# A change to a kernel

A Trainium2 kernel in raw Bass. Each change is traced through the code before it is run; then its result is given, and at the end why.

## The inputs

From the reference program:

~~~python
kernel_name = 'mk_dlrm_tower_d1_rec_r8_325c94'
~~~

The reference program's inputs, by name, type and shape:

~~~text
dense_ctx: float32 [2048, 16]
ids: int32 [2048, 40]
tbl_0: float32 [12500, 64]
tbl_1: float32 [1250, 64]
tbl_2: float32 [1250, 64]
tbl_3: float32 [125000, 64]
tbl_4: float32 [1250, 64]
tbl_5: float32 [12500, 64]
tbl_6: float32 [125000, 64]
tbl_7: float32 [1000, 64]
tbl_8: float32 [1000, 64]
tbl_9: float32 [125000, 64]
tbl_10: float32 [12500, 64]
tbl_11: float32 [1250, 64]
tbl_12: float32 [12500, 64]
tbl_13: float32 [1250, 64]
tbl_14: float32 [1000, 64]
tbl_15: float32 [1250, 64]
tbl_16: float32 [1250, 64]
tbl_17: float32 [1250, 64]
tbl_18: float32 [1250, 64]
tbl_19: float32 [1250, 64]
tbl_20: float32 [1000, 64]
tbl_21: float32 [1000, 64]
tbl_22: float32 [1250, 64]
tbl_23: float32 [1000, 64]
tbl_24: float32 [1250, 64]
tbl_25: float32 [12500, 64]
tbl_26: float32 [12500, 64]
tbl_27: float32 [1250, 64]
tbl_28: float32 [1250, 64]
tbl_29: float32 [12500, 64]
tbl_30: float32 [1250, 64]
tbl_31: float32 [1000, 64]
tbl_32: float32 [1000, 64]
tbl_33: float32 [1000, 64]
tbl_34: float32 [1000, 64]
tbl_35: float32 [1250, 64]
tbl_36: float32 [1250, 64]
tbl_37: float32 [1000, 64]
tbl_38: float32 [1000, 64]
tbl_39: float32 [1250, 64]
W_top1: float32 [796, 512]
b_top1: float32 [512]
W_top2: float32 [512, 256]
b_top2: float32 [256]
W_top3: float32 [256, 1]
L0_rec_W: float32 [780, 64, 64]
~~~

## The kernel

This version passes the check below.

~~~python
import concourse.bass as bass
import concourse.mybir as mybir
import numpy as np
from contextlib import ExitStack
B, F, D, DENSE = 2048, 40, 64, 16
N1, N2 = 512, 256
P128 = 128
SIZES = (512, 512, 512, 512)
GROUPS = len(SIZES)
GB = max(SIZES)
FIRST_ROW = [sum(SIZES[:_g]) for _g in range(GROUPS)]
TILES = [_s // P128 for _s in SIZES]
PAIRS = F // 2
JP = 4
J0 = PAIRS - JP
B_ROWS = 8
B_PAIRS = 2 * B_ROWS * 2 * JP
def row_items(k):
    last = J0 if k < B_ROWS else PAIRS
    out = [("b", k)] if k < B_ROWS else []
    out += [("a", k, jp) for jp in range(last - 1, k, -1)]
    return out + ([("d", k)] if k % 2 == 0 else [])
def group_units(g):
    out, owed = [], []
    for k in reversed(range(PAIRS)):
        items = row_items(k)
        if items and items[0][0] == "b":
            owed += [("b", k, t) for t in range(TILES[g])]
            items = items[1:]
        for n, item in enumerate(items):
            out.append(item)
            if owed and (n % 2 or k == 0):
                out.append(owed.pop(0))
    return out[:-6] + owed + out[-6:]
GROUP_UNITS = [group_units(_g) for _g in range(GROUPS)]
U0 = [sum(len(_u) for _u in GROUP_UNITS[:_g]) for _g in range(GROUPS + 1)]
UNITS = [(_g, _u) for _g in range(GROUPS) for _u in GROUP_UNITS[_g]]
TOTAL = len(UNITS)
A_AT = [_n for _n in range(TOTAL) if UNITS[_n][1][0] != "b"]
B_AT = [_n for _n in range(TOTAL) if UNITS[_n][1][0] == "b"]
A_INDEX = {_n: _a for _a, _n in enumerate(A_AT)}
B_INDEX = {_n: _b for _b, _n in enumerate(B_AT)}
A_ITEMS = [_u for _u in GROUP_UNITS[0] if _u[0] != "b"]
QUADS = len(A_ITEMS) // 2
PART = 32
PART_ENDS = (QUADS - 2 * PART, QUADS - PART, QUADS)
ZT = 2 * len(PART_ENDS) + 1
H2 = ZT - 3
DENSE_AT = ((24, 0), (56, 8))
B0 = [sum(B_ROWS * _t for _t in TILES[:_g]) for _g in range(GROUPS + 1)]
def z_part(q):
    part = sum(q >= end for end in PART_ENDS)
    return part, q - (PART_ENDS[part - 1] if part else 0)
def z_place(block, half):
    part, at = z_part(block // 4)
    return 32 * (block % 4) + at, 2 * part + half
def unit_pairs(item):
    k = item[1]
    if item[0] == "d":
        return [(0, 1, 2 * k, 2 * k + 1, False), (1, 0, 2 * k + 2, 2 * k + 3, True)]
    return [(b, h, 2 * k + b, 2 * item[2] + h, False) for b in range(2) for h in range(2)]
U_SLOTS, P_SLOTS, PB_SLOTS, STAGE_SLOTS = 3, 8, 2, 5
LAG = 3
MLP_STEPS = N1 // P128 + N2 // P128 + 1
W_COLS, WB_COLS = 2 * D, 2 * JP * D
CHUNK, W_SLOTS = 10 * W_COLS, 3
def w_layout():
    at, place = 0, {}
    for unit in GROUP_UNITS[0]:
        item = unit[:2] if unit[0] == "b" else unit
        if item in place:
            continue
        cols = WB_COLS if item[0] == "b" else W_COLS
        if at % CHUNK + cols > CHUNK:
            at += CHUNK - at % CHUNK
        place[item] = at
        at += cols
    return place, -(-at // CHUNK)
W_AT, W_LOADS = w_layout()
def w_of(n):
    g, unit = UNITS[n]
    at = W_AT[unit[:2] if unit[0] == "b" else unit]
    return g * W_LOADS + at // CHUNK, at % CHUNK
W_LAST = {}
for _n in range(TOTAL):
    W_LAST[w_of(_n)[0]] = _n
FIRST_USE = {}
for _n in range(TOTAL):
    _g, _u = UNITS[_n]
    FIRST_USE.setdefault((_g, _u[1]), _n)
    if _u[0] != "b":
        FIRST_USE.setdefault((_g, _u[2] if _u[0] == "a" else _u[1] + 1), _n)
def gathers(m):
    return 2 * TILES[m // PAIRS]
def stage_index(m):
    g, r = divmod(m, PAIRS)
    return g * (PAIRS - JP) + r - JP
def ring_count(m):
    g, r = divmod(m, PAIRS)
    if r < JP:
        return sum(gathers(x * PAIRS + r) for x in range(g + 1))
    return sum(gathers(x) for x in range(m + 1)
               if x % PAIRS >= JP and (stage_index(m) - stage_index(x)) % STAGE_SLOTS == 0)
RAMP_UNITS, PAIR_LEAD = 112, 8
def pace(m):
    return RAMP_UNITS + (m - PAIRS) * (TOTAL // GROUPS) // PAIRS
def gather_after(m, i):
    if m < PAIRS:
        return 0
    return pace(m) + (pace(m + 1) - pace(m)) * i // gathers(m)
def tr_at(m):
    g, r = divmod(m, PAIRS)
    first = FIRST_USE[g, PAIRS - 1 - r]
    if g == 0:
        return first - 0.5 + 0.01 * r if r < 9 else min(first - 4.5, 6.4 * m - 16)
    return min(pace(m) + PAIR_LEAD + 10.3, first - 1.5 + 0.01 * r)
def red_at(q):
    return min(A_AT[2 * q + 1] + LAG + 0.1, TOTAL - 0.4 + 0.0001 * q)
def ztr_at(g):
    return B_AT[B0[g + 1] - 1] + 5.2
def mlp_at(g, m):
    at = red_at((g + 1) * QUADS - 1)
    return at + 0.01 * (m + 1) if g == GROUPS - 1 else int(at) + (m + 1 + (m >= 4) + (m == 6)) * 4 + 0.6
def pe_order():
    steps = [(tr_at(m), ("tr", *divmod(m, PAIRS))) for m in range(GROUPS * PAIRS)]
    steps += [(n, ("main", UNITS[n][0], n)) for n in range(TOTAL)]
    steps += [(red_at(q), ("red", *divmod(q, QUADS))) for q in range(GROUPS * QUADS)]
    steps += [(ztr_at(g), ("ztr", g, 0)) for g in range(GROUPS)]
    steps += [(mlp_at(g, m), ("mlp", g, m)) for g in range(GROUPS) for m in range(MLP_STEPS)]
    return [s for _, s in sorted(steps, key=lambda x: x[0])]
PE_STEPS = pe_order()
U_USES = [s for s in PE_STEPS if s[0] != "red"]
U_AT = {s: k for k, s in enumerate(U_USES)}
def act_order():
    steps = [(tr_at(m) + 0.00001, ("v", *divmod(m, PAIRS))) for m in range(GROUPS * PAIRS)]
    steps += [(red_at(g * QUADS + end - 1) + 0.00001, ("z", g, p)) for g in range(GROUPS)
              for p, end in enumerate(PART_ENDS)]
    steps += [(ztr_at(g) + 0.00001, ("zb", g, 0)) for g in range(GROUPS)]
    steps += [(mlp_at(g, m) + 0.00001, ("mlp", g, m)) for g in range(GROUPS) for m in range(MLP_STEPS)]
    return [s for _, s in sorted(steps, key=lambda x: x[0])]
ACT_STEPS = act_order()
Z_STEPS = [s for s in ACT_STEPS if s[0] in ("z", "zb")]
Z_COUNT = {s: n + 1 for n, s in enumerate(Z_STEPS)}
def z_tiles(step):
    return (ZT - 1,) if step[0] == "zb" else (2 * step[2], 2 * step[2] + 1)
def build(nc, ids, tables, dense_t, w_units, w1, b1, w2, b2, w3, y):
    fp32, i32 = mybir.dt.float32, mybir.dt.int32
    ALU = mybir.AluOpType
    ACT = mybir.ActivationFunctionType
    AX = mybir.AxisListType
    ctx = ExitStack()
    with ctx:
        def sb(name, shape, dt=fp32):
            return ctx.enter_context(nc.sbuf_tensor(name, shape, dt))
        def sem(name):
            return ctx.enter_context(nc.semaphore(name))
        V = sb("V", [P128, 2, PAIRS, GB])
        VN = sb("VN", [P128, 2, GB // P128, WB_COLS])
        wf = sb("wf", [P128, W_SLOTS, CHUNK])
        P = sb("P", [P128, P_SLOTS, 2, GB])
        PB = sb("PB", [P128, PB_SLOTS, 2, WB_COLS])
        zB = sb("zB", [P128, GB // P128, B_PAIRS])
        z = sb("z", [P128, ZT, GB])
        w1s = sb("w1s", [P128, ZT, N1])
        w2s = sb("w2s", [P128, N1 // P128, N2])
        w3s = sb("w3s", [P128, N2 // P128])
        b1s = sb("b1s", [P128, N1 // P128])
        b2s = sb("b2s", [P128, N2 // P128])
        h1 = sb("h1", [P128, N1 // P128, GB])
        stage = sb("stage", [P128, STAGE_SLOTS, GB // P128, P128])
        idx = sb("idx", [P128, B // P128, F], i32)
        ident = sb("ident", [P128, P128])
        sel = sb("sel", [P128, 63])
        Ups = ctx.enter_context(nc.psum_tensor("Ups", [P128, U_SLOTS, 2, 512], fp32))
        Zps = ctx.enter_context(nc.psum_tensor("Zps", [P128, 2, 512], fp32))
        idx_loaded = sem("idx_loaded")
        consts_loaded = sem("consts_loaded")
        ident_zeroed = sem("ident_zeroed")
        ident_ready = sem("ident_ready")
        sel_zeroed = sem("sel_zeroed")
        sel_ready = sem("sel_ready")
        gathered = [sem(f"gathered{n}") for n in range(STAGE_SLOTS)]
        natural = [sem(f"natural{n}") for n in range(JP)]
        wf_loaded = [sem(f"wf_loaded{n}") for n in range(W_SLOTS)]
        dense_loaded = sem("dense_loaded")
        tr_done = sem("tr_done")
        main_done = sem("main_done")
        red_done = sem("red_done")
        ztr_done = sem("ztr_done")
        mlp_done = sem("mlp_done")
        mul_done = sem("mul_done")
        b_done = sem("b_done")
        v_done = sem("v_done")
        z_done = sem("z_done")
        mlp_out = sem("mlp_out")
        y_written = sem("y_written")
        block = ctx.enter_context(nc.Block())
        def wait(eng, s, value):
            if value > 0:
                eng.wait_ge(s, value)
        def natural_rows(m, t):
            g, r = divmod(m, PAIRS)
            if r < JP:
                at = P128 * (JP - 1 - r)
                return VN[:, g % 2, t, at:at + P128]
            return stage[:, stage_index(m) % STAGE_SLOTS, t, :]
        def landed(m):
            r = m % PAIRS
            return natural[r] if r < JP else gathered[stage_index(m) % STAGE_SLOTS]
        @block.sync
        def _(sp):
            sp.dma_start(idx[:, :, :], ids).then_inc(idx_loaded, 16)
            for c in range(GROUPS * W_LOADS):
                if c == W_SLOTS:
                    for dst, src in (
                        (w1s[:, :, :], w1),
                        (w2s[:, :, :], w2.rearrange("(k p) n -> p k n", p=P128)),
                        (w3s[:, :], w3),
                        (b1s[:, :], b1),
                        (b2s[:, :], b2),
                    ):
                        sp.dma_start(dst, src).then_inc(consts_loaded, 16)
                if c >= W_SLOTS:
                    sp.wait_ge(main_done, W_LAST[c - W_SLOTS] + 1)
                x = c % W_LOADS
                sp.dma_start(wf[:, c % W_SLOTS, :], w_units[:, x * CHUNK:(x + 1) * CHUNK]
                             ).then_inc(wf_loaded[c % W_SLOTS], 16)
            sp.wait_ge(y_written, 16 * GROUPS)
        @block.gpsimd
        def _(pool):
            pool.memset(ident[:, :], 0.0).then_inc(ident_zeroed, 1)
            pool.wait_ge(ident_zeroed, 1)
            pool.affine_select(out=ident[:, :], in_=ident[:, :], compare_op=ALU.not_equal, fill=1.0, base=0,
                               pattern=[[-1, P128]], channel_multiplier=1).then_inc(ident_ready, 1)
            pool.wait_ge(idx_loaded, 16)
            for m in range(GROUPS * PAIRS):
                g, r = divmod(m, PAIRS)
                if r == 0 and g > 1:
                    pool.wait_ge(mul_done, U0[g - 1])
                if r >= JP and stage_index(m) >= STAGE_SLOTS:
                    before = stage_index(m) - STAGE_SLOTS
                    pool.wait_ge(tr_done, before // (PAIRS - JP) * PAIRS + before % (PAIRS - JP) + JP + 1)
                for t in range(TILES[g]):
                    for f in range(2):
                        wait(pool, mul_done, gather_after(m, 2 * t + f))
                        field = 2 * (PAIRS - 1 - r) + f
                        pool.indirect_dma_start(
                            out=natural_rows(m, t)[:, D * f:D * f + D], out_offset=None, in_=tables[field][:, :],
                            in_offset=bass.IndirectOffsetOnAxis(
                                ap=idx[:, FIRST_ROW[g] // P128 + t, field:field + 1], axis=0),
                        ).then_inc(landed(m), 16)
        @block.scalar
        def _(act):
            for step in ACT_STEPS:
                kind, g, x = step
                rows = SIZES[g]
                if kind == "v":
                    slot = U_AT[("tr", g, x)] % U_SLOTS
                    act.wait_ge(tr_done, g * PAIRS + x + 1)
                    if g > 1:
                        act.wait_ge(mul_done, U0[g - 1])
                    act.copy(V[:, g % 2, PAIRS - 1 - x, :rows], Ups[:, slot, 0, :rows]).then_inc(v_done, 1)
                elif kind == "z":
                    act.wait_ge(red_done, g * QUADS + PART_ENDS[x])
                    if g:
                        act.wait_ge(mlp_done, (g - 1) * MLP_STEPS + 4)
                    if g and 2 * x == H2:
                        act.wait_ge(y_written, 16 * g)
                    act.copy(z[:, 2 * x:2 * x + 2, :rows], Zps[:, :, :rows]).then_inc(z_done, 1)
                    if x == 0:
                        act.wait_ge(z_done, Z_COUNT[step])
                        for at, n in DENSE_AT:
                            act.dma_start(z[at:at + 8, 0, :rows], dense_t[n:n + 8, FIRST_ROW[g]:FIRST_ROW[g] + rows]
                                          ).then_inc(dense_loaded, 16)
                elif kind == "zb":
                    slot = U_AT[("ztr", g, 0)] % U_SLOTS
                    act.wait_ge(ztr_done, g + 1)
                    if g:
                        act.wait_ge(mlp_done, (g - 1) * MLP_STEPS + 4)
                    act.copy(z[:, ZT - 1, :rows], Ups[:, slot, 0, :rows]).then_inc(z_done, 1)
                else:
                    slot = U_AT[("mlp", g, x)] % U_SLOTS
                    out = Ups[:, slot, 0, :rows]
                    if g == 0 and x == 0:
                        act.wait_ge(consts_loaded, 16 * 5)
                    act.wait_ge(mlp_done, g * MLP_STEPS + x + 1)
                    if x < 4:
                        act.activation(h1[:, x, :rows], out, ACT.Relu, bias=b1s[:, x:x + 1]).then_inc(mlp_out, 1)
                    elif x < 6:
                        act.activation(z[:, H2 + x - 4, :rows], out, ACT.Relu, bias=b2s[:, x - 4:x - 3]
                                       ).then_inc(mlp_out, 1)
                    else:
                        act.copy(z[0:1, H2, :rows], out[0:1, :]).then_inc(mlp_out, 1)
                        act.wait_ge(mlp_out, (g + 1) * MLP_STEPS)
                        act.dma_start(y[FIRST_ROW[g]:FIRST_ROW[g] + rows, :].rearrange("n o -> o n"), z[0:1, H2, :rows]
                                      ).then_inc(y_written, 16)
        @block.vector
        def _(dve):
            dve.memset(sel[:, :], 0.0).then_inc(sel_zeroed, 1)
            dve.wait_ge(sel_zeroed, 1)
            dve.memset(sel[:, 31:32], 1.0).then_inc(sel_ready, 1)
            def row_sums(n):
                g, (_, k, t) = UNITS[n]
                i = B_INDEX[n]
                at = 4 * JP * (B_ROWS - 1 - k)
                dve.wait_ge(mul_done, n + 1)
                wait(dve, ztr_done, g)
                dve.tensor_reduce(zB[:, t, at:at + 4 * JP],
                                  PB[:, i % PB_SLOTS, :, :].rearrange("p b (j e) -> p (b j) e", e=D), AX.X, ALU.add
                                  ).then_inc(b_done, 1)
            owed = None
            for n in range(TOTAL):
                g, unit = UNITS[n]
                rows, slot, k = SIZES[g], U_AT[("main", g, n)] % U_SLOTS, unit[1]
                dve.wait_ge(main_done, n + 1)
                if unit[0] == "b":
                    wait(dve, b_done, B_INDEX[n] - PB_SLOTS + 1)
                    v = VN[:, g % 2, unit[2]:unit[2] + 1, :].to_broadcast([P128, 2, WB_COLS])
                    dve.tensor_tensor(PB[:, B_INDEX[n] % PB_SLOTS, :, :], Ups[:, slot, :, :], v, ALU.mult
                                      ).then_inc(mul_done, 1)
                else:
                    if unit[0] == "d":
                        v = V[:, g % 2, k:k + 2, :rows]
                    else:
                        v = V[:, g % 2, unit[2]:unit[2] + 1, :rows].to_broadcast([P128, 2, rows])
                    wait(dve, red_done, (A_INDEX[n] - P_SLOTS) // 2 + 1)
                    dve.tensor_tensor(P[:, A_INDEX[n] % P_SLOTS, :, :rows], Ups[:, slot, :, :rows], v, ALU.mult
                                      ).then_inc(mul_done, 1)
                if owed is not None:
                    row_sums(owed)
                owed = n if unit[0] == "b" else None
        @block.tensor
        def _(pe):
            pe.wait_ge(ident_ready, 1)
            pe.wait_ge(sel_ready, 1)
            def wait_slot(step):
                at = U_AT[step] - U_SLOTS
                if at < 0:
                    return
                kind, g, x = U_USES[at]
                if kind == "main":
                    pe.wait_ge(mul_done, x + 1)
                elif kind == "tr":
                    pe.wait_ge(v_done, g * PAIRS + x + 1)
                elif kind == "ztr":
                    pe.wait_ge(z_done, Z_COUNT[("zb", g, 0)])
                else:
                    pe.wait_ge(mlp_out, g * MLP_STEPS + x + 1)
            for step in PE_STEPS:
                kind, g, x = step
                size = SIZES[g]
                if kind != "red":
                    wait_slot(step)
                    slot = U_AT[step] % U_SLOTS
                if kind == "tr":
                    m = g * PAIRS + x
                    pe.wait_ge(landed(m), 16 * ring_count(m))
                    for t in range(TILES[g]):
                        last = pe.transpose(Ups[:, slot, 0, P128 * t:P128 * (t + 1)], natural_rows(m, t), ident[:, :])
                    last.then_inc(tr_done, 1)
                elif kind == "main":
                    unit = UNITS[x][1]
                    k = unit[1]
                    c, at = w_of(x)
                    pe.wait_ge(wf_loaded[c % W_SLOTS], 16 * (c // W_SLOTS + 1))
                    pe.wait_ge(v_done, g * PAIRS + PAIRS - k)
                    for strip in range(4):
                        out = slice(32 * strip, 32 * strip + 32)
                        for b in range(2):
                            rows = slice(D * b, D * b + D)
                            if unit[0] == "b":
                                r0 = P128 * unit[2] + 32 * strip
                                last = pe.matmul(Ups[out, slot, b, :], V[rows, g % 2, k, r0:r0 + 32],
                                                 wf[rows, c % W_SLOTS, at:at + WB_COLS], start=True, stop=True)
                            else:
                                field = k + 1 if unit[0] == "d" and b else k
                                last = pe.matmul(Ups[out, slot, b, :size],
                                                 wf[rows, c % W_SLOTS, at + 32 * strip:at + 32 * strip + 32],
                                                 V[rows, g % 2, field, :size], start=True, stop=True)
                    last.then_inc(main_done, 1)
                elif kind == "red":
                    part, at = z_part(x)
                    second = A_AT[2 * (g * QUADS + x) + 1]
                    pe.wait_ge(mul_done, second + 1)
                    if at == 0:
                        copied = ("z", g, part - 1) if part else ("z", g - 1, len(PART_ENDS) - 1)
                        wait(pe, z_done, Z_COUNT.get(copied, 0))
                    for strip in range(4):
                        a = 2 * (g * QUADS + x) + strip // 2
                        out = slice(32 * strip, 32 * strip + 32)
                        for h in range(2):
                            rows = slice(D * h, D * h + D)
                            last = pe.matmul(Zps[out, h, :size], sel[rows, 31 - at:63 - at],
                                             P[rows, a % P_SLOTS, strip % 2, :size],
                                             start=at == 0, stop=x + 1 == PART_ENDS[part])
                    last.then_inc(red_done, 1)
                elif kind == "ztr":
                    pe.wait_ge(b_done, B0[g + 1])
                    for t in range(TILES[g]):
                        last = pe.transpose(Ups[:, slot, 0, P128 * t:P128 * (t + 1)], zB[:, t, :], ident[:, :])
                    last.then_inc(ztr_done, 1)
                elif x < 4:
                    if x == 0:
                        pe.wait_ge(consts_loaded, 16 * 5)
                        pe.wait_ge(dense_loaded, 16 * len(DENSE_AT) * (g + 1))
                    ready = [s for s in Z_STEPS if s[1] == g]
                    tiles = [(s, k) for s in ready for k in z_tiles(s)]
                    for n, (s, k) in enumerate(tiles):
                        if x == 0:
                            pe.wait_ge(z_done, Z_COUNT[s])
                        last = pe.matmul(Ups[:, slot, 0, :size], w1s[:, k, P128 * x:P128 * (x + 1)], z[:, k, :size],
                                         start=n == 0, stop=n == ZT - 1)
                    last.then_inc(mlp_done, 1)
                elif x < 6:
                    for k in range(4):
                        if x == 4:
                            pe.wait_ge(mlp_out, g * MLP_STEPS + k + 1)
                        last = pe.matmul(Ups[:, slot, 0, :size], w2s[:, k, P128 * (x - 4):P128 * (x - 3)],
                                         h1[:, k, :size], start=k == 0, stop=k == 3)
                    last.then_inc(mlp_done, 1)
                else:
                    for k in range(2):
                        pe.wait_ge(mlp_out, g * MLP_STEPS + 5 + k)
                        last = pe.matmul(Ups[0:1, slot, 0, :size], w3s[:, k:k + 1], z[:, H2 + k, :size],
                                         start=k == 0, stop=k == 1)
                    last.then_inc(mlp_done, 1)
def kernel(**inputs):
    import concourse.bacc as bacc
    from concourse.bass_utils import run_bass_kernel_spmd
    W = np.asarray(inputs["L0_rec_W"])
    W1 = np.asarray(inputs["W_top1"])
    first = {}
    for i in range(F):
        first[i] = sum(F - 1 - a for a in range(i)) - i - 1
    wu = np.zeros((2, D, W_LOADS * CHUNK), W.dtype)
    w1 = np.zeros((P128, ZT, N1), W1.dtype)
    for n, item in enumerate(A_ITEMS):
        for block, half, i, j, turned in unit_pairs(item):
            at = W_AT[item] + D * half
            wu[block, :, at:at + D] = W[first[i] + j].T if turned else W[first[i] + j]
            row, tile = z_place(2 * n + block, half)
            w1[row, tile] = W1[first[i] + j]
    for k in range(B_ROWS):
        for b in range(2):
            for j in range(2 * JP):
                pair = first[2 * k + b] + 2 * J0 + j
                at = W_AT["b", k] + D * j
                wu[b, :, at:at + D] = W[pair]
                w1[4 * JP * (B_ROWS - 1 - k) + 2 * JP * b + j, ZT - 1] = W1[pair]
    pairs = F * (F - 1) // 2
    for at, n in DENSE_AT:
        w1[at:at + 8, 0] = W1[pairs + n:pairs + n + 8]
    arrays = {
        "ids": np.ascontiguousarray(np.asarray(inputs["ids"]).reshape(B // P128, P128, F).transpose(1, 0, 2)),
        "dense_t": np.ascontiguousarray(np.asarray(inputs["dense_ctx"]).T),
        "w_units": wu.reshape(P128, W_LOADS * CHUNK),
        "w1": w1,
        "b1": np.ascontiguousarray(np.asarray(inputs["b_top1"]).reshape(-1, P128).T),
        "w2": np.ascontiguousarray(inputs["W_top2"]),
        "b2": np.ascontiguousarray(np.asarray(inputs["b_top2"]).reshape(-1, P128).T),
        "w3": np.ascontiguousarray(np.asarray(inputs["W_top3"]).reshape(-1, P128).T),
    }
    for f in range(F):
        arrays[f"tbl_{f}"] = np.ascontiguousarray(inputs[f"tbl_{f}"])
    nc = bacc.Bacc("TRN2", target_bir_lowering=False, num_devices=1)
    t = {k: nc.dram_tensor(k, a.shape, mybir.dt.from_np(a.dtype), kind="ExternalInput").ap()
         for k, a in arrays.items()}
    y = nc.dram_tensor("y", [B, 1], mybir.dt.float32, kind="ExternalOutput").ap()
    build(nc, t["ids"], [t[f"tbl_{f}"] for f in range(F)], t["dense_t"], t["w_units"], t["w1"], t["b1"],
          t["w2"], t["b2"], t["w3"], y)
    r = run_bass_kernel_spmd(nc, [arrays], core_ids=[0])
    return r.results[0]["y"]
~~~

## The check

Each version is built for the chip and then run in the instruction-level simulator with its race detector on. The run must end, and the outputs must be finite and agree with the reference within bounds. A version can fail by a data race, a semaphore race, a deadlock, NaN or inf, wrong values, a read of memory that it has not written, or a refusal by the build. The simulator fills memory that was never written with NaN and refuses most reads of bytes that still belong to an earlier tile. The race detector takes semaphore waits and drains, with what follows from them, as order. Queue order serves between TensorE's matmuls and transposes, except in the row-tile case below; on another engine it does not order a compute instruction's write after an earlier compute instruction's read, whatever the distance. It also counts as data races, when nothing orders them, two engines on one PSUM bank and 32-partition quadrant, reads included; two matmuls from different row tiles of one tiling mode into one bank and quadrant; and two Pool instructions in which different Q7 cores both read or both write the same 16 partitions, the cores being counted from each operand's start partition. A wait on an engine's compute instruction covers its earlier compute instructions. Most reads of SBUF or PSUM bytes last written under another tensor's name are refused, padding included.

## Change 1, to the kernel above

~~~diff
--- before.py
+++ after.py
@@ -13,7 +13,7 @@
 PAIRS = F // 2
 JP = 4
 J0 = PAIRS - JP
-B_ROWS = 8
+B_ROWS = 16
 B_PAIRS = 2 * B_ROWS * 2 * JP
 def row_items(k):
     last = J0 if k < B_ROWS else PAIRS
@@ -21,17 +21,20 @@
     out += [("a", k, jp) for jp in range(last - 1, k, -1)]
     return out + ([("d", k)] if k % 2 == 0 else [])
 def group_units(g):
-    out, owed = [], []
+    out, owed, due = [], [], 0
     for k in reversed(range(PAIRS)):
         items = row_items(k)
         if items and items[0][0] == "b":
             owed += [("b", k, t) for t in range(TILES[g])]
             items = items[1:]
-        for n, item in enumerate(items):
+        for item in items:
             out.append(item)
-            if owed and (n % 2 or k == 0):
+            due = min(due + (1 if g == 0 else 0.52), 1)
+            if owed and due == 1:
                 out.append(owed.pop(0))
-    return out[:-6] + owed + out[-6:]
+                due = 0
+    tail = [u for u in out if u[0] != "b"][-8:]
+    return [u for u in out if u not in tail] + owed + tail
 GROUP_UNITS = [group_units(_g) for _g in range(GROUPS)]
 U0 = [sum(len(_u) for _u in GROUP_UNITS[:_g]) for _g in range(GROUPS + 1)]
 UNITS = [(_g, _u) for _g in range(GROUPS) for _u in GROUP_UNITS[_g]]
@@ -45,28 +48,37 @@
 PART = 32
 PART_ENDS = (QUADS - 2 * PART, QUADS - PART, QUADS)
 ZT = 2 * len(PART_ENDS) + 1
-H2 = ZT - 3
-DENSE_AT = ((24, 0), (56, 8))
+ZB_TILE = ZT - 2
+H2 = ZB_TILE - 2
+DENSE_ROW = 16
 B0 = [sum(B_ROWS * _t for _t in TILES[:_g]) for _g in range(GROUPS + 1)]
 def z_part(q):
     part = sum(q >= end for end in PART_ENDS)
     return part, q - (PART_ENDS[part - 1] if part else 0)
 def z_place(block, half):
     part, at = z_part(block // 4)
-    return 32 * (block % 4) + at, 2 * part + half
+    if part == 0:
+        return 32 * (block % 4) + at + PART_ENDS[0] * half, 0
+    return 32 * (block % 4) + at, 2 * part - 1 + half
 def unit_pairs(item):
     k = item[1]
     if item[0] == "d":
         return [(0, 1, 2 * k, 2 * k + 1, False), (1, 0, 2 * k + 2, 2 * k + 3, True)]
     return [(b, h, 2 * k + b, 2 * item[2] + h, False) for b in range(2) for h in range(2)]
-U_SLOTS, P_SLOTS, PB_SLOTS, STAGE_SLOTS = 3, 8, 2, 5
+def on_act(i):
+    return i % 3 != 2
+def act_sums(i):
+    return sum(on_act(x) for x in range(i))
+def v_slot(g, k):
+    return 2 * J0 + k - J0 if k >= J0 else g % 2 * J0 + k
+U_SLOTS, P_SLOTS, PB_SLOTS, STAGE_SLOTS = 3, 8, 3, 4
 LAG = 3
 MLP_STEPS = N1 // P128 + N2 // P128 + 1
 W_COLS, WB_COLS = 2 * D, 2 * JP * D
 CHUNK, W_SLOTS = 10 * W_COLS, 3
-def w_layout():
+def w_layout(g):
     at, place = 0, {}
-    for unit in GROUP_UNITS[0]:
+    for unit in GROUP_UNITS[g]:
         item = unit[:2] if unit[0] == "b" else unit
         if item in place:
             continue
@@ -76,14 +88,18 @@
         place[item] = at
         at += cols
     return place, -(-at // CHUNK)
-W_AT, W_LOADS = w_layout()
+W_PLACES = [w_layout(_g) for _g in range(min(GROUPS, 2))]
+W_LOADS = [W_PLACES[min(_g, 1)][1] for _g in range(GROUPS)]
+CHUNKS = [(_g, _x) for _g in range(GROUPS) for _x in range(W_LOADS[_g])]
+W_SETS = [0, W_LOADS[0], W_LOADS[0] + W_LOADS[1]]
 def w_of(n):
     g, unit = UNITS[n]
-    at = W_AT[unit[:2] if unit[0] == "b" else unit]
-    return g * W_LOADS + at // CHUNK, at % CHUNK
+    at = W_PLACES[min(g, 1)][0][unit[:2] if unit[0] == "b" else unit]
+    return sum(W_LOADS[:g]) + at // CHUNK, at % CHUNK
 W_LAST = {}
 for _n in range(TOTAL):
     W_LAST[w_of(_n)[0]] = _n
+J_LAST = [max(_n for _n in range(TOTAL) if UNITS[_n][0] == _g and UNITS[_n][1][1] >= J0) for _g in range(GROUPS)]
 FIRST_USE = {}
 for _n in range(TOTAL):
     _g, _u = UNITS[_n]
@@ -117,7 +133,7 @@
 def red_at(q):
     return min(A_AT[2 * q + 1] + LAG + 0.1, TOTAL - 0.4 + 0.0001 * q)
 def ztr_at(g):
-    return B_AT[B0[g + 1] - 1] + 5.2
+    return B_AT[B0[g + 1] - 1] + 7.2
 def mlp_at(g, m):
     at = red_at((g + 1) * QUADS - 1)
     return at + 0.01 * (m + 1) if g == GROUPS - 1 else int(at) + (m + 1 + (m >= 4) + (m == 6)) * 4 + 0.6
@@ -132,17 +148,22 @@
 U_USES = [s for s in PE_STEPS if s[0] != "red"]
 U_AT = {s: k for k, s in enumerate(U_USES)}
 def act_order():
-    steps = [(tr_at(m) + 0.00001, ("v", *divmod(m, PAIRS))) for m in range(GROUPS * PAIRS)]
+    steps = [(tr_at(m) + 0.3, ("v", *divmod(m, PAIRS))) for m in range(GROUPS * PAIRS)]
     steps += [(red_at(g * QUADS + end - 1) + 0.00001, ("z", g, p)) for g in range(GROUPS)
-              for p, end in enumerate(PART_ENDS)]
+              for p, end in enumerate(PART_ENDS) if p]
+    steps += [(red_at(g * QUADS + PART_ENDS[0] - 1) + 0.00001, ("z0", g, 0)) for g in range(GROUPS)]
+    steps += [(B_AT[i] + 1.5 + 0.2 * j, ("sum", i, j)) for i in range(len(B_AT)) if on_act(i) for j in range(4 * JP)]
     steps += [(ztr_at(g) + 0.00001, ("zb", g, 0)) for g in range(GROUPS)]
     steps += [(mlp_at(g, m) + 0.00001, ("mlp", g, m)) for g in range(GROUPS) for m in range(MLP_STEPS)]
     return [s for _, s in sorted(steps, key=lambda x: x[0])]
 ACT_STEPS = act_order()
 Z_STEPS = [s for s in ACT_STEPS if s[0] in ("z", "zb")]
 Z_COUNT = {s: n + 1 for n, s in enumerate(Z_STEPS)}
+Z0_BEFORE = {A_AT[2 * (_g * QUADS + PART_ENDS[0]) - 1] + LAG + 2: _g for _g in range(GROUPS)}
+def z0_tile(g):
+    return ZT if g % 2 else 0
 def z_tiles(step):
-    return (ZT - 1,) if step[0] == "zb" else (2 * step[2], 2 * step[2] + 1)
+    return (ZB_TILE, ZB_TILE + 1) if step[0] == "zb" else (2 * step[2] - 1, 2 * step[2])
 def build(nc, ids, tables, dense_t, w_units, w1, b1, w2, b2, w3, y):
     fp32, i32 = mybir.dt.float32, mybir.dt.int32
     ALU = mybir.AluOpType
@@ -154,13 +175,13 @@
             return ctx.enter_context(nc.sbuf_tensor(name, shape, dt))
         def sem(name):
             return ctx.enter_context(nc.semaphore(name))
-        V = sb("V", [P128, 2, PAIRS, GB])
+        V = sb("V", [P128, 2 * J0 + JP, GB])
         VN = sb("VN", [P128, 2, GB // P128, WB_COLS])
         wf = sb("wf", [P128, W_SLOTS, CHUNK])
         P = sb("P", [P128, P_SLOTS, 2, GB])
         PB = sb("PB", [P128, PB_SLOTS, 2, WB_COLS])
         zB = sb("zB", [P128, GB // P128, B_PAIRS])
-        z = sb("z", [P128, ZT, GB])
+        z = sb("z", [P128, ZT + 1, GB])
         w1s = sb("w1s", [P128, ZT, N1])
         w2s = sb("w2s", [P128, N1 // P128, N2])
         w3s = sb("w3s", [P128, N2 // P128])
@@ -189,7 +210,10 @@
         ztr_done = sem("ztr_done")
         mlp_done = sem("mlp_done")
         mul_done = sem("mul_done")
-        b_done = sem("b_done")
+        sums_act = sem("sums_act")
+        sums_dve = sem("sums_dve")
+        z0_copied = sem("z0_copied")
+        z0_done = sem("z0_done")
         v_done = sem("v_done")
         z_done = sem("z_done")
         mlp_out = sem("mlp_out")
@@ -210,7 +234,7 @@
         @block.sync
         def _(sp):
             sp.dma_start(idx[:, :, :], ids).then_inc(idx_loaded, 16)
-            for c in range(GROUPS * W_LOADS):
+            for c, (group, load) in enumerate(CHUNKS):
                 if c == W_SLOTS:
                     for dst, src in (
                         (w1s[:, :, :], w1),
@@ -222,7 +246,12 @@
                         sp.dma_start(dst, src).then_inc(consts_loaded, 16)
                 if c >= W_SLOTS:
                     sp.wait_ge(main_done, W_LAST[c - W_SLOTS] + 1)
-                x = c % W_LOADS
+                for g in range(GROUPS):
+                    if c == w_of(J_LAST[g])[0] + 4:
+                        sp.wait_ge(z0_done, g + 1)
+                        sp.dma_start(z[DENSE_ROW:DENSE_ROW + DENSE, z0_tile(g), :SIZES[g]],
+                                     dense_t[:, FIRST_ROW[g]:FIRST_ROW[g] + SIZES[g]]).then_inc(dense_loaded, 16)
+                x = W_SETS[min(group, 1)] + load
                 sp.dma_start(wf[:, c % W_SLOTS, :], w_units[:, x * CHUNK:(x + 1) * CHUNK]
                              ).then_inc(wf_loaded[c % W_SLOTS], 16)
             sp.wait_ge(y_written, 16 * GROUPS)
@@ -253,31 +282,45 @@
         def _(act):
             for step in ACT_STEPS:
                 kind, g, x = step
+                if kind == "sum":
+                    n = B_AT[g]
+                    (group, (_, k, t)), (b, j) = UNITS[n], divmod(x, 2 * JP)
+                    at = 4 * JP * (B_ROWS - 1 - k) + x
+                    if x == 0:
+                        act.wait_ge(mul_done, n + 1)
+                        wait(act, ztr_done, group)
+                    p = PB[:, g % PB_SLOTS, b, D * j:D * j + D]
+                    last = act.activation(p, p, ACT.Copy, accum_out=zB[:, t, at:at + 1])
+                    if x == 4 * JP - 1:
+                        last.then_inc(sums_act, 1)
+                    continue
                 rows = SIZES[g]
                 if kind == "v":
                     slot = U_AT[("tr", g, x)] % U_SLOTS
                     act.wait_ge(tr_done, g * PAIRS + x + 1)
+                    if x < JP and g:
+                        act.wait_ge(mul_done, J_LAST[g - 1] + 1)
+                    if x >= JP and g > 1:
+                        act.wait_ge(mul_done, U0[g - 1])
+                    act.copy(V[:, v_slot(g, PAIRS - 1 - x), :rows], Ups[:, slot, 0, :rows]).then_inc(v_done, 1)
+                elif kind == "z0":
+                    act.wait_ge(red_done, g * QUADS + PART_ENDS[0])
                     if g > 1:
-                        act.wait_ge(mul_done, U0[g - 1])
-                    act.copy(V[:, g % 2, PAIRS - 1 - x, :rows], Ups[:, slot, 0, :rows]).then_inc(v_done, 1)
+                        act.wait_ge(mlp_done, (g - 2) * MLP_STEPS + 4)
+                    act.copy(z[:, z0_tile(g), :rows], Zps[:, 0, :rows]).then_inc(z0_copied, 1)
                 elif kind == "z":
                     act.wait_ge(red_done, g * QUADS + PART_ENDS[x])
                     if g:
                         act.wait_ge(mlp_done, (g - 1) * MLP_STEPS + 4)
-                    if g and 2 * x == H2:
+                    if g and 2 * x - 1 == H2:
                         act.wait_ge(y_written, 16 * g)
-                    act.copy(z[:, 2 * x:2 * x + 2, :rows], Zps[:, :, :rows]).then_inc(z_done, 1)
-                    if x == 0:
-                        act.wait_ge(z_done, Z_COUNT[step])
-                        for at, n in DENSE_AT:
-                            act.dma_start(z[at:at + 8, 0, :rows], dense_t[n:n + 8, FIRST_ROW[g]:FIRST_ROW[g] + rows]
-                                          ).then_inc(dense_loaded, 16)
+                    act.copy(z[:, 2 * x - 1:2 * x + 1, :rows], Zps[:, :, :rows]).then_inc(z_done, 1)
                 elif kind == "zb":
                     slot = U_AT[("ztr", g, 0)] % U_SLOTS
                     act.wait_ge(ztr_done, g + 1)
                     if g:
                         act.wait_ge(mlp_done, (g - 1) * MLP_STEPS + 4)
-                    act.copy(z[:, ZT - 1, :rows], Ups[:, slot, 0, :rows]).then_inc(z_done, 1)
+                    act.copy(z[:, ZB_TILE:ZB_TILE + 2, :rows], Ups[:, slot, :, :rows]).then_inc(z_done, 1)
                 else:
                     slot = U_AT[("mlp", g, x)] % U_SLOTS
                     out = Ups[:, slot, 0, :rows]
@@ -307,28 +350,38 @@
                 wait(dve, ztr_done, g)
                 dve.tensor_reduce(zB[:, t, at:at + 4 * JP],
                                   PB[:, i % PB_SLOTS, :, :].rearrange("p b (j e) -> p (b j) e", e=D), AX.X, ALU.add
-                                  ).then_inc(b_done, 1)
+                                  ).then_inc(sums_dve, 1)
             owed = None
             for n in range(TOTAL):
                 g, unit = UNITS[n]
                 rows, slot, k = SIZES[g], U_AT[("main", g, n)] % U_SLOTS, unit[1]
                 dve.wait_ge(main_done, n + 1)
                 if unit[0] == "b":
-                    wait(dve, b_done, B_INDEX[n] - PB_SLOTS + 1)
+                    i = B_INDEX[n] - PB_SLOTS
+                    if i >= 0 and on_act(i):
+                        dve.wait_ge(sums_act, act_sums(i + 1))
+                    elif i >= 0:
+                        dve.wait_ge(sums_dve, i + 1 - act_sums(i + 1))
                     v = VN[:, g % 2, unit[2]:unit[2] + 1, :].to_broadcast([P128, 2, WB_COLS])
                     dve.tensor_tensor(PB[:, B_INDEX[n] % PB_SLOTS, :, :], Ups[:, slot, :, :], v, ALU.mult
                                       ).then_inc(mul_done, 1)
                 else:
                     if unit[0] == "d":
-                        v = V[:, g % 2, k:k + 2, :rows]
+                        v = V[:, v_slot(g, k):v_slot(g, k) + 2, :rows]
                     else:
-                        v = V[:, g % 2, unit[2]:unit[2] + 1, :rows].to_broadcast([P128, 2, rows])
+                        jp = v_slot(g, unit[2])
+                        v = V[:, jp:jp + 1, :rows].to_broadcast([P128, 2, rows])
                     wait(dve, red_done, (A_INDEX[n] - P_SLOTS) // 2 + 1)
                     dve.tensor_tensor(P[:, A_INDEX[n] % P_SLOTS, :, :rows], Ups[:, slot, :, :rows], v, ALU.mult
                                       ).then_inc(mul_done, 1)
                 if owed is not None:
                     row_sums(owed)
-                owed = n if unit[0] == "b" else None
+                owed = n if unit[0] == "b" and not on_act(B_INDEX[n]) else None
+                if n in Z0_BEFORE:
+                    g = Z0_BEFORE[n]
+                    z0 = z[:, z0_tile(g), :SIZES[g]]
+                    dve.wait_ge(z0_copied, g + 1)
+                    dve.tensor_tensor(z0, Zps[:, 1, :SIZES[g]], z0, ALU.add).then_inc(z0_done, 1)
         @block.tensor
         def _(pe):
             pe.wait_ge(ident_ready, 1)
@@ -370,45 +423,52 @@
                             rows = slice(D * b, D * b + D)
                             if unit[0] == "b":
                                 r0 = P128 * unit[2] + 32 * strip
-                                last = pe.matmul(Ups[out, slot, b, :], V[rows, g % 2, k, r0:r0 + 32],
+                                last = pe.matmul(Ups[out, slot, b, :], V[rows, v_slot(g, k), r0:r0 + 32],
                                                  wf[rows, c % W_SLOTS, at:at + WB_COLS], start=True, stop=True)
                             else:
                                 field = k + 1 if unit[0] == "d" and b else k
                                 last = pe.matmul(Ups[out, slot, b, :size],
                                                  wf[rows, c % W_SLOTS, at + 32 * strip:at + 32 * strip + 32],
-                                                 V[rows, g % 2, field, :size], start=True, stop=True)
+                                                 V[rows, v_slot(g, field), :size], start=True, stop=True)
                     last.then_inc(main_done, 1)
                 elif kind == "red":
                     part, at = z_part(x)
                     second = A_AT[2 * (g * QUADS + x) + 1]
                     pe.wait_ge(mul_done, second + 1)
                     if at == 0:
-                        copied = ("z", g, part - 1) if part else ("z", g - 1, len(PART_ENDS) - 1)
-                        wait(pe, z_done, Z_COUNT.get(copied, 0))
+                        if part == 1:
+                            pe.wait_ge(z0_done, g + 1)
+                        else:
+                            copied = ("z", g, part - 1) if part else ("z", g - 1, len(PART_ENDS) - 1)
+                            wait(pe, z_done, Z_COUNT.get(copied, 0))
                     for strip in range(4):
                         a = 2 * (g * QUADS + x) + strip // 2
                         out = slice(32 * strip, 32 * strip + 32)
                         for h in range(2):
                             rows = slice(D * h, D * h + D)
-                            last = pe.matmul(Zps[out, h, :size], sel[rows, 31 - at:63 - at],
+                            to = at if part else at + PART_ENDS[0] * h
+                            last = pe.matmul(Zps[out, h, :size], sel[rows, 31 - to:63 - to],
                                              P[rows, a % P_SLOTS, strip % 2, :size],
                                              start=at == 0, stop=x + 1 == PART_ENDS[part])
                     last.then_inc(red_done, 1)
                 elif kind == "ztr":
-                    pe.wait_ge(b_done, B0[g + 1])
-                    for t in range(TILES[g]):
-                        last = pe.transpose(Ups[:, slot, 0, P128 * t:P128 * (t + 1)], zB[:, t, :], ident[:, :])
+                    pe.wait_ge(sums_act, act_sums(B0[g + 1]))
+                    pe.wait_ge(sums_dve, B0[g + 1] - act_sums(B0[g + 1]))
+                    for h in range(2):
+                        for t in range(TILES[g]):
+                            last = pe.transpose(Ups[:, slot, h, P128 * t:P128 * (t + 1)],
+                                                zB[:, t, P128 * h:P128 * (h + 1)], ident[:, :])
                     last.then_inc(ztr_done, 1)
                 elif x < 4:
                     if x == 0:
                         pe.wait_ge(consts_loaded, 16 * 5)
-                        pe.wait_ge(dense_loaded, 16 * len(DENSE_AT) * (g + 1))
+                        pe.wait_ge(dense_loaded, 16 * (g + 1))
                     ready = [s for s in Z_STEPS if s[1] == g]
-                    tiles = [(s, k) for s in ready for k in z_tiles(s)]
+                    tiles = [(None, z0_tile(g))] + [(s, k) for s in ready for k in z_tiles(s)]
                     for n, (s, k) in enumerate(tiles):
-                        if x == 0:
+                        if x == 0 and s:
                             pe.wait_ge(z_done, Z_COUNT[s])
-                        last = pe.matmul(Ups[:, slot, 0, :size], w1s[:, k, P128 * x:P128 * (x + 1)], z[:, k, :size],
+                        last = pe.matmul(Ups[:, slot, 0, :size], w1s[:, k % ZT, P128 * x:P128 * (x + 1)], z[:, k, :size],
                                          start=n == 0, stop=n == ZT - 1)
                     last.then_inc(mlp_done, 1)
                 elif x < 6:
@@ -432,28 +492,34 @@
     first = {}
     for i in range(F):
         first[i] = sum(F - 1 - a for a in range(i)) - i - 1
-    wu = np.zeros((2, D, W_LOADS * CHUNK), W.dtype)
+    wu = np.zeros((2, D, W_SETS[-1] * CHUNK), W.dtype)
     w1 = np.zeros((P128, ZT, N1), W1.dtype)
+    for g, (places, _) in enumerate(W_PLACES):
+        for item, at in places.items():
+            at += W_SETS[g] * CHUNK
+            if item[0] == "b":
+                for b in range(2):
+                    for j in range(2 * JP):
+                        wu[b, :, at + D * j:at + D * j + D] = W[first[2 * item[1] + b] + 2 * J0 + j]
+            else:
+                for block, half, i, j, turned in unit_pairs(item):
+                    w = W[first[i] + j]
+                    wu[block, :, at + D * half:at + D * half + D] = w.T if turned else w
     for n, item in enumerate(A_ITEMS):
-        for block, half, i, j, turned in unit_pairs(item):
-            at = W_AT[item] + D * half
-            wu[block, :, at:at + D] = W[first[i] + j].T if turned else W[first[i] + j]
+        for block, half, i, j, _ in unit_pairs(item):
             row, tile = z_place(2 * n + block, half)
             w1[row, tile] = W1[first[i] + j]
     for k in range(B_ROWS):
         for b in range(2):
             for j in range(2 * JP):
-                pair = first[2 * k + b] + 2 * J0 + j
-                at = W_AT["b", k] + D * j
-                wu[b, :, at:at + D] = W[pair]
-                w1[4 * JP * (B_ROWS - 1 - k) + 2 * JP * b + j, ZT - 1] = W1[pair]
+                at = 4 * JP * (B_ROWS - 1 - k) + 2 * JP * b + j
+                w1[at % P128, ZB_TILE + at // P128] = W1[first[2 * k + b] + 2 * J0 + j]
     pairs = F * (F - 1) // 2
-    for at, n in DENSE_AT:
-        w1[at:at + 8, 0] = W1[pairs + n:pairs + n + 8]
+    w1[DENSE_ROW:DENSE_ROW + DENSE, 0] = W1[pairs:]
     arrays = {
         "ids": np.ascontiguousarray(np.asarray(inputs["ids"]).reshape(B // P128, P128, F).transpose(1, 0, 2)),
         "dense_t": np.ascontiguousarray(np.asarray(inputs["dense_ctx"]).T),
-        "w_units": wu.reshape(P128, W_LOADS * CHUNK),
+        "w_units": wu.reshape(P128, W_SETS[-1] * CHUNK),
         "w1": w1,
         "b1": np.ascontiguousarray(np.asarray(inputs["b_top1"]).reshape(-1, P128).T),
         "w2": np.ascontiguousarray(inputs["W_top2"]),
~~~

### Trace

1. The diff, in order.
 - `B_ROWS` becomes 16, and `group_units` paces b units with `due` and keeps an 8-item tail.
 - z layout: `ZB_TILE`, `H2`, `DENSE_ROW`, `z_place`.
 - `v_slot` and a smaller `V`; `PB_SLOTS` 3, `STAGE_SLOTS` 4.
 - `w_layout(g)`, `CHUNKS`, `J_LAST`.
 - `ztr_at` +7.2; `act_order` gains "sum" and "z0" and moves "v" to +0.3.
 - Semaphores `sums_act`, `sums_dve`, `z0_copied`, `z0_done` replace `b_done`.
 - The dense load moves to SP; ACT, DVE and PE bodies and the host packing follow.

2. Counts. `J0` = 16. Rows 19..16 give 8 A items, rows 15..0 give 120 + 8, so 136 in all. `QUADS` = 68, `PART_ENDS` = (4, 36, 68), `ZT` = 7, `ZB_TILE` = 5, `H2` = 3. There are 64 b units, so 200 units a group and `TOTAL` = 800. Group 0 places a b after each A item while any is owed. Later groups place one after items 1, 3, ..., 127 of the 128. Each b appears once, before the tail.

3. Space, bytes per partition: V 73728, VN 16384, wf 15360, P 32768, PB 12288, zB 4096, z 16384, w1s 14336, w2s 4096, w3s/b1s/b2s 32, h1 8192, stage 8192, idx 2560, ident 512, sel 252. The total is 209180. The Trainium skill's SBUF page gives about 208 KiB, 212992, so this fits. PSUM keeps its 8 banks.

4. Is `V` overwritten early, now that rows 16..19 have one copy? Slots 32..35 are read only by units with k >= 16, since `last = J0` for k < 16. `act.wait_ge(mul_done, J_LAST[g - 1] + 1)` covers them: `J_LAST[0]` = 7, the group 1 transposes start at 130.3, and each multiply follows its matmul. Other rows keep `mul_done, U0[g - 1]`. Slices `v_slot(g, k):+2` for d14, d16, d18 are 14–15 (+16 for odd g), 32–33, 34–35, contiguous.

5. Transpose order. Group 0: -0.5, -0.49, 1.52, 3.53, 7.54, 7.55, 11.56, 15.57, 23.58, 27.5, 39.5, 51.5, 60.8, ..., 105.6. Group 1: 130.3 + 10r, below first use (k = 8: 240.3 against 244; k = 9: 230.3 against 235). It rises with m, so the counts on `tr_done` and `v_done` hold. With four stage slots Pool waits for the staged transpose four back, about 40 units earlier within groups 1 to 3; no cycle arises.

6. Weights. A b's four t uses span at most 6 A items in groups 1 and up, 768 columns, under three chunks of 1280. `W_LAST[c - W_SLOTS]` therefore never needs a chunk not yet loaded. The host fills both sets at `W_SETS[g] * CHUNK`, which matches `x = W_SETS[min(group, 1)] + load`.

7. Can SP's dense wait hang? The first 8 A items occupy 1024 columns of the group's first chunk, so the wait precedes loading chunk +4. `z0_done` comes after DVE unit U0+12 (8th A unit U0+7, plus 5), which needs chunks +0 and +1 only. PE's quad 3 is at U0+10.1, ACT's z0 right after, and PE's part 1 starts at 13.1 once `z0_done` has come. No dependency goes backwards.

8. Could `dense_loaded` be met by the wrong DMA? MLP step 0 of g−1 sits at U0[g]+6.6 on PE and waits for dense g−1. PE's quad 3 of g at U0[g]+10.1 leads to z0 and only then to dense g. The DMAs are therefore separated by the wait.

9. Part 0. `to = at + 4*h` uses rows 0–3 from bank 0 and 4–7 from bank 1; the selector zeroes the rest, so the sum agrees with `z_place`. ACT copies bank 0, DVE waits `z0_copied` and reads bank 1: one PSUM operand, legal. PE's part 1 waits `z0_done`, so no bank is shared in time. Dense rows 16–31 are overwritten afterwards, and `w1[16:32, 0]` matches. Tile 7 is fully written by the copy, and `k % ZT` picks weight tile 0. Reusing a z0 tile waits for `mlp_done` of group g−2.

10. Tiles 1–2 and 3–4 come from parts 1 and 2, 5–6 from zB; `2 * x - 1 == H2` holds at x = 2 and keeps the `y_written` wait. The MLP sums 1+2+2+2 = 7 tiles, matching `stop=n == ZT - 1`.

11. Sums. PB slot is i % 3, slot 2 always DVE's. ACT waits `mul_done` at x == 0, writes `zB[:, t, at:at + 1]`, and increments on x == 15. `dve.wait_ge(sums_act, act_sums(i + 1))` protects reuse, including the in-place ACT write. `zB` columns of the two engines are disjoint, and `wait(act, ztr_done, group)` orders the next group's. All 256 columns are written before ztr, which waits on both counts. Column 16(15−k)+8b+j matches the host's `at`. The two banks of ztr are freed by the zb `z_done`.

12. Is there a cycle between ACT and DVE where b units are consecutive? In groups 1–3 four b units end at n+2, n+3, n+4, n+5. In groups 1 and 3 the multiply at n+5 needs the sum of the one at n+2, whose last step stands at (n+2)+1.5+3.0 = n+6.5. The newer b's first sum also stands at n+6.5. 0.2*15 rounds to 3.0, so this is a tie; the sort is stable and the list is built with i ascending, so the older finishes first. Other ACT steps before it need only multiplies older than the one at n+5, or transposes whose slot, three uses back, is n+3 or older. Closed, narrowly.

13. "v" at +0.3: a main three uses later waits on it. At 210.6 v precedes ACT's MLP step at 210.60001. No three slot uses fall inside 0.3 while a transpose is pending; the MLP steps 0.01 apart occur only at the very end.

14. `activation` with `ACT.Copy` and `accum_out`: the Trainium skill says ACTIVATE can give an accumulator output, operands are fp32 in SBUF, and input equals output element by element. Whether the builder starts the accumulator fresh is not printed; the write into an unwritten `zB` column relies on it.

15. No fault was followed to a failure. The riskiest new access is ACT's in-place summing of PB with its `zB` output, closed by `sums_act` at DVE and PE and by the stable tie of step 12. The forecast is a pass.

Verdict before the run: it passes the check (chance of passing: 84 in 100).

### Result

The version passed the check.

## Why change 1 passed

A near version deadlocked:

~~~text
DeadlockException: Deadlock detected!
simulate(): machine quiescent with 47 timeline(s) still parked — deadlock:
  core 0 I-20655: parked on SemWait { wait: SyncWait { sync_type: semaphore, id: 129, ant_name: Some("z_done"), wait_mode: sem_ge_imm, wait_value: Some(12), wait_reg: None }, receive_overhead_ns: 29 }
  core 0 I-20712: parked on SemWait { wait: SyncWait { sync_type: semaphore, id: 131, ant_name: Some("y_written"), wait_mode: sem_ge_imm, wait_value: Some(64), wait_reg: None }, receive_overhead_ns: 0 }
[cut]
~~~

From that version to this one:

~~~diff
--- before.py
+++ after.py
@@ -34,5 +34,6 @@
                 out.append(owed.pop(0))
                 due = 0
-    return out[:-8] + owed + out[-8:]
+    tail = [u for u in out if u[0] != "b"][-8:]
+    return [u for u in out if u not in tail] + owed + tail
 GROUP_UNITS = [group_units(_g) for _g in range(GROUPS)]
 U0 = [sum(len(_u) for _u in GROUP_UNITS[:_g]) for _g in range(GROUPS + 1)]
~~~

The riskiest place is PE's order in the last group. `mlp_at` puts group 3's MLP steps just after `red_at`, capped at `TOTAL - 0.4 + 0.0001 * q`, so near 799.63. `ztr_at` is the last b unit plus 7.2. PE runs its steps in that order, and MLP step 0 waits for the zb `z_done`, which needs ztr first.

In groups 1 to 3, the loop places b units after A items 1, 3, ..., 127 of the 128 in rows 15 to 0, so `owed` is empty at the end. The near version's `out[:-8] + owed + out[-8:]` therefore left the last b at unit 798. Its ztr sorted to 805.2, after MLP.

There are three `Z_STEPS` per group, and in the near version the zb of group 3 sorts last of all, so it is the twelfth. The message does not name the engines, but only PE's code waits on `z_done`, so PE parked on `z_done` 12; only SP waits for `y_written` 64, which is `16 * GROUPS`.

Here `tail = [u for u in out if u[0] != "b"][-8:]` moves every b ahead of eight A items. The last b is unit 791, ztr sits at 798.2, and the zb copy precedes the MLP. Groups 0 to 2 are spared by the later `mlp_at`, at group start + 206.6 against 205.2 at most. The rule comes from the code: a wait must not stand before its producer on one in-order engine.

The trace in hindsight. The forecast was right, but no step compared `ztr_at` with `mlp_at` in group 3 (798.2 against about 799.63), the order that the near version got wrong. Steps 2 and 12 came closest, with b units ahead of the tail.

Step 2 is false in "Later groups place one after items 1, 3, ..., 127": the finished list does so only to item 119; the b units of items 121, 123, 125 and 127 move in front of item 121. Step 12 uses the true layout.

Step 14 rested on the unprinted start of the accumulator; the simulator's pass settles it there, and the chip is not run.

To carry over. When units are re-paced in a kernel whose engine order is sorted by computed times, compare the last group's times of producer and consumer on the same engine, here `ztr_at` and the capped `mlp_at`, using the finished unit list.
